# A change to a kernel

A Trainium2 kernel in raw Bass. Each change is traced through the code before it is run; then its result is given, and at the end why.

## The inputs

From the reference program:

~~~python
kernel_name = 'mk_seq_preln_d1_jaxref_r4_b359d8'
~~~

The reference program's inputs, by name, type and shape:

~~~text
L0_attn_x: float32 [16, 512, 256]
L0_attn_W_attn: float32 [256, 768]
L0_attn_b_attn: float32 [768]
L0_attn_W_proj: float32 [256, 256]
L0_attn_b_proj: float32 [256]
L0_ffn_ln_scale: float32 [256]
L0_ffn_ln_bias: float32 [256]
L0_ffn_gate_w: float32 [8, 256]
L0_ffn_Wg: float32 [8, 256, 512]
L0_ffn_Wu: float32 [8, 256, 512]
L0_ffn_Wd: float32 [8, 512, 256]
L0_ffn_sWg: float32 [256, 512]
L0_ffn_sWu: float32 [256, 512]
L0_ffn_sWd: float32 [512, 256]
~~~

## The kernel

This version passes the check below. Parts that the changes do not touch are left out, as marked.

~~~python
from contextlib import ExitStack
import numpy as np
import concourse.bass as bass
from concourse import mybir
F32 = mybir.dt.float32
F32R = mybir.dt.float32r
F16 = mybir.dt.float16
BF16 = mybir.dt.bfloat16
I32 = mybir.dt.int32
ALU = mybir.AluOpType
ACT = mybir.ActivationFunctionType
AX_X = mybir.AxisListType.X
RMAX = bass.bass_isa.ReduceOp.max
P = 128
BEFORE_MAX = 38
EPS = 1e-5
X_SCALE = 2048.0
# ... lines 18 to 23 stand in the diff
    def link(self, engine, instruction):
        instruction.then_inc(self.sem, 1)
        self.n += 1
        engine.wait_ge(self.sem, self.base + self.n)
def some(value):
    return not isinstance(value, int) or value > 0
def build(nc, x, w_attn, b_attn, w_proj, b_proj, ln_scale, ln_bias, gate_w, Wg, Wu, Wd, sWg, sWu, sWd, rope, out):
    NTOK, C = x.shape
# ... lines 32 to 35 left out
    HD = C // H
# ... lines 37 to 40 left out
    E = Wg.shape[0]
    HID = Wg.shape[2]
    TILES = NTOK // P
    BLOCKS = (2 * NTOK + E * (P - 1)) // P
    BLOCKS += BLOCKS % 2
    CC, HC = C // P, HID // P
    WG, WU, WD = 0, 2 * CC * HID, 4 * CC * HID
    SLOT = 4 * CC * HID + 2 * HC * C
    def scratch(name, shape, dt):
        return nc.dram_tensor(name, shape, dt, kind="Internal").ap()
    x1_d = scratch("x1_d", (NTOK, C), F32)
    xhl_d = scratch("xhl_d", (NTOK + P, 2 * C), F16)
    tok_d = scratch("tok_d", (P * BLOCKS, 2), I32)
    xv = x.rearrange("(b t p) c -> b p t c", t=NT, p=P)
    x1v = x1_d.rearrange("(b j t p) c -> b j p t c", j=2, t=2, p=P)
    xhlv = xhl_d[0:NTOK].rearrange("(b j t p) c -> b j p t c", j=2, t=2, p=P)
    with ExitStack() as ctx:
        def sb(name, shape, dt):
            return ctx.enter_context(nc.sbuf_tensor(name, shape, dt))
# ... lines 60 to 73 left out
        one = sb("one", [P, 1], F32)
# ... lines 75 to 95 left out
        wal = sb_a("wal", [P, 2, 3 * C], F32R)
        wp = sb_a("wp", [P, 2, C], F32)
# ... lines 98 to 103 left out
        rope_t = early[:, 9 * C:15 * C].rearrange("p (a k n) -> p a k n", a=2, k=3)
        x_in = sb_a("x_in", [P, 2, NT, C], F32)
        xn = sb_a("xn", [P, NT, C], F32)
# ... lines 107 to 112 left out
        qkh = sb_a("qkh", [P, 4, T], F16)
        qkl = sb_a("qkl", [P, 4, T], F16)
        q_op = sb_a("q_op", [P, H // 2, T], F16)
        k_op = sb_a("k_op", [P, H, T], F16)
# ... lines 117 to 121 left out
        y = sb_a("y", [P, 2, C], F32)
        y_t = sb_a("y_t", [P, 2, 2, P], F32)
        xres = sb_a("xres", [P, NT, C], F32)
        x1 = sb_a("x1", [P, 2, 2, C], F32)
        st6b = sb_a("st6b", [P, 2, 6], F32)
        mvb = sb_a("mvb", [P, 2, 2], F32)
        rstdb = sb_a("rstdb", [P, 2], F32)
        xf = sb_a("xf", [P, 2, C], F32)
        xhl = sb_a("xhl", [P, 2, 2, 2, C], F16)
# ... lines 131 to 143 stand in the diff
        xtl = spare[:, 4 * 4 * 2 * C:4 * 4 * 2 * C + 2 * 2 * 2 * CC * P].rearrange(
            "p (a t c n) -> p a t c n", a=2, t=2, c=2 * CC)
        zero_h = sb("zero_h", [P, 2 * C], F16)
        ones_b = sb("ones_b", [P, P], BF16)
# ... lines 148 to 159 left out
        iota_b = sb("iota_b", [1, BLOCKS], F32)
        incl = sb("incl", [P, E, TILES], F32)
        zeros = sb("zeros", [P, TILES], F32)
        nblk = sb("nblk", [P, 4, E], F32)
        slot_f = sb("slot_f", [P, 2, TILES], F32)
        slot_i = sb("slot_i", [P, 2, TILES], I32)
        row_i = sb("row_i", [P, 3, 2, TILES], I32)
        dest_i = sb("dest_i", [P, TILES, 2], I32)
        tok_w = sb("tok_w", [P, TILES, 2, 2], I32)
        tok_rows = sb("tok_rows", [P, BLOCKS, 2], I32)
        no_tok = sb("no_tok", [P, BLOCKS, 2], I32)
        row_w = sb("row_w", [P, BLOCKS], F32)
# ... lines 172 to 181 stand in the diff
        ps_r = bank[6:8]
        names = ("k_zeroed const_in w_in x_in0 x_in1 res_in ops0 ops1 ops2 ops3 "
                 "pool_const attn_w qk_topped biascols scales_done "
                 "xn_done shift_done xnT_in xh_done xl_done qk_in qkh_done qkl_done v_in v_done "
                 "s_in max_done m_in m_done t_in exp_done sel_done pv_in o_done "
# ... lines 187 to 197 stand in the diff
        ops_in = [S[f"ops{g}"] for g in range(4)]
        x_loaded = [S["x_in0"], S["x_in1"]]
        x1_stored = [S["x1_out0"], S["x1_out1"]]
        xhl_stored = [S["xhl_out0"], S["xhl_out1"]]
# ... lines 202 to 224 left out
        def batches(engine, body, link=None, links=0):
            full = dict(cur=True, prev=True, prev2=True, nxt=True, nxt2=True)
# ... lines 227 to 229 left out
            before = link.n if link else 0
            with engine.Fori(0, LOOPS) as i:
                if link:
                    link.base = i * links
                body(2 * i + 3, 1, **full)
                body(2 * i + 4, 0, **full)
            if link:
                assert link.n - before == links, link.n - before
                link.base, link.n = 0, before + LOOPS * links
            body(NB - 3, 1, **full)
            body(NB - 2, 0, **{**full, "nxt2": False})
# ... lines 241 to 247 stand in the diff
        lrow_loaded = [S[f"lrow_in{k}"] for k in range(4)]
        LQ = TILES // 4
        LOGITS_END = LQ // 2
# ... lines 251 to 254 left out
        N_SH = TILES
        N_ALL = TILES + BLOCKS
        def shared_blocks(engine, body, beside=None, first=None, second=None, middle=None, link=None, links=0):
            for n in range(4):
                body(n, n % 2, n // 2, n > 0, True)
            with engine.Fori(2, LOGITS_END // 2) as i:
# ... lines 261 to 266 left out
            before = link.n if link else 0
            with engine.Fori(0, E // 2) as i:
                if link:
                    link.base = i * links
# ... lines 271 to 274 left out
            if link:
                assert link.n - before == links, link.n - before
                link.base, link.n = 0, before + E // 2 * links
# ... lines 278 to 282 left out
            with engine.Fori(0, E // 2 - 1) as i:
# ... lines 284 to 288 left out
            for k in range(4):
                n = TILES - 4 + k
                body(n, n % 2, n // 2, True, False)
                if second:
                    for m in pieces[k]:
# ... lines 294 to 305 stand in the diff
                                                   None, ALU.bitwise_and))
            link.link(dve, nc.vector.reciprocal(inv[:, r], top[:, r]))
            link.link(dve, nc.vector.tensor_scalar(wsc[:, r], inv[:, r], 2.0 ** 14, None, ALU.mult))
        def scale_columns(dve, link, r):
            power_scale(dve, link, r)
            nc.vector.tensor_scalar(silu_s[:, r:r + 1], top[:, r, 0:1], 2.0 ** -25, None, ALU.mult)
            nc.vector.tensor_scalar(h_s[:, r:r + 1], inv[:, r, 0:1], 2.0 ** -28, None, ALU.mult)
            link.link(dve, nc.vector.scalar_tensor_tensor(out=y_s[:, r:r + 1], in0=top[:, r, 0:1],
                                                          scalar=2.0 ** -11, in1=top[:, r, 1:2],
                                                          op0=ALU.mult, op1=ALU.mult))
            link.link(dve, nc.vector.tensor_tensor(y_s[:, r:r + 1], y_s[:, r:r + 1], top[:, r, 2:3], ALU.mult))
            nc.vector.tensor_copy(wsc[:, r, 3:4], wsc[:, r, 0:1]).then_inc(S["wlo_done" if r == 0 else "top_in"], 1)
        MATS = ((WG, CC * HID), (WU, CC * HID), (WD, HC * C))
        block = ctx.enter_context(nc.Block())
        @block.sync
        def _(sp):
            def load_x(b, par):
                sp.dma_start(x_in[:, par], xv[b]).then_inc(x_loaded[par], 16)
            def load_group(n, g):
                j = g // 2
                sp.wait_ge(S["qkl_done"], 4 * n + 2 * j + 2)
                sp.sem_inc(S["sp_passed"], 1)
                if some(4 * UN * n + UN * (g + 1) - 4 * UN):
                    sp.wait_ge(S["t_in"], 4 * UN * n + UN * (g + 1) - 4 * UN)
                    sp.sem_inc(S["sp_passed"], 1)
# ... lines 331 to 341 left out
            sp.dma_start(wa[0:1, 2, :], b_attn.unsqueeze(0)).then_inc(S["w_in"], 16)
            sp.dma_start(cs[:], rope.unsqueeze(0).broadcast_to([P, 2, 256])).then_inc(S["w_in"], 16)
            load_x(0, 0)
            load_x(1, 1)
            sp.dma_start(bvb[:], b_attn[2 * C:].unsqueeze(0).broadcast_to([P, C])).then_inc(S["const_in"], 16)
            sp.dma_start(bpb[:], b_proj.unsqueeze(0).broadcast_to([P, C])).then_inc(S["const_in"], 16)
# ... lines 348 to 351 left out
            sp.dma_start(gate_t[:], gate_w).then_inc(S["misc_in"], 16)
            sp.dma_start(lns[:, 0], ln_scale).then_inc(S["misc_in"], 16)
            sp.dma_start(lns[:, 1], ln_bias).then_inc(S["misc_in"], 16)
            sp.wait_ge(S["scales_done"], 1)
            for k, (src, n) in enumerate(((sWg, HID), (sWu, HID), (sWd, C))):
                sp.dma_start(shared_raw[:, k * CC * HID:(k + 1) * CC * HID].rearrange("p (c n) -> p c n", n=n),
                             src.rearrange("(c p) n -> p c n", p=P)).then_inc(S["shw_in"], 16)
            def store_half(b, j):
                sp.wait_ge(S["lo_done"], 2 * b + j + 1)
                sp.sem_inc(S["sp_passed"], 1)
# ... lines 362 to 364 left out
            def body(b, par, cur, prev, prev2, nxt, nxt2):
                if nxt2:
                    sp.wait_ge(S["xn_done"], b + 1)
                    sp.sem_inc(S["sp_passed"], 1)
                    load_x(b + 2, par)
                if prev:
                    if some(2 * (b - 1)):
                        sp.wait_ge(S["x1_done"], 2 * (b - 1))
                        sp.sem_inc(S["sp_passed"], 1)
                    sp.dma_start(xres[:], xv[b - 1]).then_inc(S["res_in"], 16)
                if cur:
                    load_group(b, 2)
                if prev2:
                    store_half(b - 2, 1)
                if cur:
                    load_group(b, 3)
                if nxt:
                    load_group(b + 1, 0)
                    load_group(b + 1, 1)
                if prev:
                    store_half(b - 1, 0)
                if not cur:
                    store_half(b - 1, 1)
# ... lines 388 to 391 left out
            def rows(n, par):
                if some(n - 1):
                    sp.wait_ge(S["xT_in"], n - 1)
                    sp.sem_inc(S["sp_passed"], 1)
                sp.dma_start(xrow[:, par], xhl_d[bass.ds(n * P, P), :]).then_inc(row_loaded[par], 16)
            def residual_rows(n, par):
                if some(n - 1):
                    sp.wait_ge(S["y_out"], n - 1)
                    sp.sem_inc(S["sp_passed"], 1)
                sp.dma_start(x1t[:, par], x1_d[bass.ds(n * P, P), :]).then_inc(x1_loaded[par], 16)
            def logit_rows(q, buf):
                if some(2 * q - 6):
                    sp.wait_ge(S["lxT_in"], 2 * q - 6)
                    sp.sem_inc(S["sp_passed"], 1)
# ... lines 406 to 414 left out
            sp.wait_ge(S["bconst"], 1)
            sp.dma_start(tok_d.rearrange("(p n) o -> p (n o)", p=P), no_tok[:].rearrange("p n o -> p (n o)")
                         ).then_inc(S["zero_st"], 16)
            sp.dma_start(xhl_d[NTOK:, :], zero_h[:]).then_inc(S["spare_st"], 16)
            sp.dma_start(out[NTOK:, :], zero_h[:].bitcast(F32)).then_inc(S["spare_st"], 16)
            def body(n, par, half, prev, with_logits):
                if not isinstance(n, int) or n < TILES - 2:
                    rows(n + 2, par)
                if not isinstance(n, int) or n < TILES - 1:
                    residual_rows(n + 1, 1 - par)
                if prev:
                    sp.wait_ge(S["y_out"], n)
                    sp.sem_inc(S["sp_passed"], 1)
                    sp.dma_start(out[bass.ds((n - 1) * P, P), :], ysb[:, 1 - par]).then_inc(y_stored[1 - par], 16)
                if with_logits:
                    logit_rows(2 * n + 4, 2 * par)
                    logit_rows(2 * n + 5, 2 * par + 1)
            def load_matrix(e, k):
                if some(48 * e + 16 * k):
                    sp.wait_ge(S["w_exp"], 48 * e + 16 * k)
                    sp.sem_inc(S["sp_passed"], 1)
# ... lines 436 to 438 left out
                sp.dma_start(dst.rearrange("p o (c n) -> p (o c) n", n=w.shape[2]), w).then_inc(S["w_exp"], 16)
# ... lines 440 to 460 left out
            for n in range(TILES - 4, TILES):
                if n == TILES - 1:
                    sp.wait_ge(scattered[0], 16 * TILES)
                    sp.wait_ge(scattered[1], 16 * TILES)
                    sp.dma_start(tok_rows[:].rearrange("p n o -> p (n o)"), tok_d.rearrange("(p n) o -> p (n o)", p=P)
                                 ).then_inc(S["rows_in"], 16)
                body(n, n % 2, 0, True, False)
            n = TILES - 1
            sp.wait_ge(S["y_out"], n + 1)
            sp.dma_start(out[n * P:(n + 1) * P, :], ysb[:, n % 2]).then_inc(y_stored[n % 2], 16)
        @block.gpsimd
        def _(pool):
# ... lines 473 to 484 left out
            nc.gpsimd.affine_select(out=mask[:], in_=mask[:], compare_op=ALU.is_ge, fill=MASKED, base=0,
                                    pattern=[[-1, P]], channel_multiplier=1).then_inc(S["pool_const"], 1)
# ... lines 487 to 490 left out
            nc.gpsimd.affine_select(out=k_sel, in_=k_sel, compare_op=ALU.not_equal, fill=-SHIFT_UNIT, base=0,
                                    pattern=[[0, NG], [-1, GH], [0, T]],
                                    channel_multiplier=1).then_inc(S["pool_const"], 1)
            pool.wait_ge(S["pool_const"], 5)
            def input_rstd(n):
                pool.wait_ge(S["var_done"], n + 1)
                pool.sem_inc(S["pool_passed"], 1)
# ... lines 498 to 502 left out
            def residual_rstd(bp, j):
                pool.wait_ge(S["varb_done"], 2 * bp + j + 1)
                pool.sem_inc(S["pool_passed"], 1)
                nc.gpsimd.tensor_tensor(rstdb[:], mvb[:, :, 1], neghalf[:, 0:2],
                                        ALU.pow).then_inc(S["rstdb_done"], 1)
            def select(G, u, half):
                pool.wait_ge(S["exp_done"], UN * G + u + 1)
                pool.sem_inc(S["pool_passed"], 1)
# ... lines 511 to 517 left out
                nc.gpsimd.affine_select(out=v, in_=v, compare_op=ALU.is_ge, fill=0.0, base=0, pattern=pat,
                                        channel_multiplier=-1).then_inc(S["sel_done"], 1)
            def body(b, par, cur, prev, prev2, nxt, nxt2):
                for g in range(NG):
                    G = 4 * b + g
                    has1 = (cur or g < 1) and (prev or g >= 1)
                    has2 = (cur or g < 2) and (prev or g >= 2)
                    for s in range(UN):
                        if s >= LAG - UN and has1:
                            select(G - 1, s + UN - LAG, (g - 1) % 2)
                        elif s < LAG - UN and has2:
                            select(G - 2, s + 2 * UN - LAG, g % 2)
                        if prev:
                            for t in range(NT):
                                if (g, s) == X_BIAS[t]:
                                    if t == 0:
                                        pool.wait_ge(S["const_in"], 48)
                                        pool.wait_ge(S["res_in"], 16 * b)
                                        pool.sem_inc(S["pool_passed"], 1)
                                    last = nc.gpsimd.tensor_tensor(xres[:, t], xres[:, t], bpb[:], ALU.add)
                                    if t == NT - 1:
                                        last.then_inc(S["xb_done"], 1)
                        if nxt2:
                            if (g, s) == RSTD:
                                input_rstd(b + 2)
                        for j, bp, there in layernorm_of(b, prev, prev2):
                            if there and (g, s) == RSTD_B[j]:
                                residual_rstd(bp, j)
                        if not cur and (g, s) == PREP_TOP:
                            pool.wait_ge(S["gprep"], 1)
                            nc.gpsimd.partition_all_reduce(top[:, 1:3, :], top[:, 1:3, :], P, RMAX
                                                           ).then_inc(S["topped"], 1)
                if not cur:
                    residual_rstd(b - 1, 1)
# ... lines 552 to 558 left out
            nc.gpsimd.iota(no_tok[:, :, 0], [[0, BLOCKS]], base=NTOK, channel_multiplier=1).then_inc(S["bconst"], 1)
            nc.gpsimd.memset(ones_b[:], 1.0)
            nc.gpsimd.memset(zeros[:], 0.0)
            nc.gpsimd.iota(iota_e[:], [[1, E]], base=0, channel_multiplier=0, allow_small_or_imprecise_dtypes=True)
            nc.gpsimd.iota(iota_j[:], [[P, TILES]], base=0, channel_multiplier=0,
                           allow_small_or_imprecise_dtypes=True)
            for k in range(2):
                nc.gpsimd.iota(tok_w[:, :, k, 0], [[P, TILES]], base=0, channel_multiplier=1)
# ... lines 567 to 572 stand in the diff
            pool.wait_ge(S["route_var"], 1)
            nc.gpsimd.tensor_tensor(rvar[:, 1], rvar[:, 0], rhalf[:], ALU.pow).then_inc(S["route_rstd"], 1)
            pool.wait_ge(S["zero_st"], 16)
            pool.wait_ge(S["slots_done"], 1)
            pool.wait_ge(S["weights_done"], 1)
            def scatter(t, par, i):
                if some(32 * i):
                    pool.wait_ge(scattered[par], 32 * i)
                    pool.sem_inc(S["pool_passed"], 1)
                nc.gpsimd.tensor_copy(to_col[:, par], dest_i[:, bass.ds(t, 1), :].rearrange("p o k -> p (o k)"))
                nc.gpsimd.tensor_copy(tw_col[:, par], tok_w[:, bass.ds(t, 1)].rearrange("p o k w -> p (o k w)")
                                      ).then_inc(S["scol"], 1)
                pool.wait_ge(S["scol"], t + 1)
                pool.sem_inc(S["pool_passed"], 1)
                for k in range(2):
                    pool.indirect_dma_start(
                        out=tok_d, out_offset=bass.IndirectOffsetOnAxis(ap=to_col[:, par, k:k + 1], axis=0),
                        in_=tw_col[:, par, 2 * k:2 * k + 2], in_offset=None).then_inc(scattered[par], 16)
            for par in range(2):
                scatter(par, par, 0)
            with pool.Fori(1, BEFORE_MAX // 2) as i:
                for par in range(2):
                    scatter(2 * i + par, par, i)
            pool.wait_ge(S["wmax_done"], 3 * E)
            nc.gpsimd.partition_all_reduce(top[:, 0, 0:3], run3[:], P, RMAX).then_inc(S["topped"], 1)
            with pool.Fori(BEFORE_MAX // 2, TILES // 2) as i:
                for par in range(2):
# ... lines 600 to 643 stand in the diff
                if t == 0:
                    act.wait_ge(S["shift_done"], n + 1)
                    if some(2 * n):
                        act.wait_ge(S["xnT_in"], 2 * n)
                last = nc.scalar.activation(xn[:, t], x_in[:, par, t], ACT.Identity, bias=shift[:, t:t + 1],
                                            scale=rstd[:, t:t + 1])
# ... lines 650 to 675 left out
            def exponentials(G, u, half):
# ... lines 677 to 679 left out
                nc.scalar.activation(prob[:, half, u, :], ps_t[u % 2][:], ACT.Exp,
                                     scale=exp_scale[:]).then_inc(S["exp_done"], 1)
# ... lines 682 to 687 left out
            def body(b, par, cur, prev, prev2, nxt, nxt2):
                for g in range(NG):
# ... lines 690 to 692 left out
                    for s in range(UN):
                        if s == M_ROWS and has1:
                            act.wait_ge(S["m_in"], G)
                            pair = 2 * ((g - 1) % 4)
                            nc.scalar.activation(
                                q_op[96:96 + GH, pair:pair + 2, :],
                                ps_m[0:GH, :].unsqueeze(1).broadcast_to([GH, 2, T]),
                                ACT.Copy, scale=1.0 / SHIFT_UNIT).then_inc(S["m_done"], 1)
# ... lines 701 to 734 left out
                        if not cur and (g, s) in PREP_HIGH:
# ... lines 736 to 738 left out
                            nc.scalar.activation(wsh[:, off:off + n], shared_raw[:, off // 2:off // 2 + n], ACT.Copy,
                                                 scale=wsc[:, 1, m:m + 1]).then_inc(S["shsplit_done"], 1)
# ... lines 741 to 748 left out
            def silu(n, par, r):
                act.wait_ge(S["g_in"], n + 1)
                if some(n - 1):
                    act.wait_ge(S["h_done"], n - 1)
                nc.scalar.activation(sg[:, par], ps_g[:], ACT.Silu, scale=silu_s[:, r:r + 1]
                                     ).then_inc(S["sg_done"], 1)
# ... lines 755 to 759 left out
            def shared(n, par, half, prev, with_logits):
                if prev:
                    high(n - 1)
                silu(n, par, 1)
# ... lines 764 to 766 left out
            def second(e, k):
                off, n = MATS[k]
                act.wait_ge(S["wlo_done"], 3 * e + 1)
                nc.scalar.activation(wbuf[:, bass.ds(e * SLOT + off, n)],
                                     wraw[:, bass.ds(e + 1, 1), off // 2:off // 2 + n],
                                     ACT.Copy, scale=wsc[:, 0, k:k + 1]).then_inc(S["whi_done"], 1)
# ... lines 773 to 776 left out
                    nc.scalar.activation(m12[:, 3], m12[:, 2], ACT.Exp).then_inc(S["exp_out"], 1)
            shared_blocks(act, shared, beside, second=second)
            high(N_SH - 1)
# ... lines 780 to 800 stand in the diff
            def stats(n, par, j):
                if j == 0:
                    dve.wait_ge(x_loaded[par], 8 * n + 16 - 8 * par)
# ... lines 804 to 809 left out
            def variance(n):
                dve.wait_ge(S["stats_taken"], n + 1)
                dve.sem_inc(S["dve_passed"], 1)
# ... lines 813 to 815 left out
                nc.vector.tensor_scalar(mv[:, :, 1], mv[:, :, 1], EPS, None,
                                        ALU.add).then_inc(S["var_done"], 1)
            def input_shift(n):
                dve.wait_ge(S["rstd_done"], n + 1)
                nc.vector.scalar_tensor_tensor(out=shift[:], in0=mv[:, :, 0], scalar=-1.0, in1=rstd[:],
                                               op0=ALU.mult, op1=ALU.mult).then_inc(S["shift_done"], 1)
# ... lines 822 to 825 left out
            def qk_low(n, i, src=ps_q):
                dve.wait_ge(S["qkh_done"], 4 * n + i + 1)
                nc.vector.scalar_tensor_tensor(out=qkl[:, i, :], in0=src[:], scalar=bcol[:, i:i + 1],
                                               in1=qkh[:, i, :], op0=ALU.add,
# ... lines 830 to 917 left out
            def divide(bp, q):
# ... lines 919 to 924 left out
                nc.vector.tensor_tensor(y[:, q % 2].rearrange("p (h d) -> p h d", d=HD), ov[:, :, 0:HD],
                                        rec[:, q % 2].unsqueeze(2).broadcast_to([P, H, HD]),
                                        ALU.mult).then_inc(S["y_done"], 1)
# ... lines 928 to 941 left out
            def residual_variance(bp, j):
                dve.wait_ge(S["x1_taken"], 2 * bp + j + 1)
                dve.sem_inc(S["dve_passed"], 1)
# ... lines 945 to 948 left out
                nc.vector.tensor_scalar(mvb[:, :, 1], mvb[:, :, 1], EPS, None,
                                        ALU.add).then_inc(S["varb_done"], 1)
# ... lines 951 to 965 left out
            def prepare_maxima():
                dve.wait_ge(S["shw_in"], 48)
                dve.wait_ge(S["misc_in"], 48)
# ... lines 969 to 992 left out
            def prepare_low(m):
                off, n = MATS[m]
                dve.wait_ge(S["shsplit_done"], m + 1)
                nc.vector.scalar_tensor_tensor(out=wsh[:, off + n:off + 2 * n],
                                               in0=shared_raw[:, off // 2:off // 2 + n],
                                               scalar=wsc[:, 1, m:m + 1], in1=wsh[:, off:off + n],
                                               op0=ALU.mult, op1=ALU.subtract).then_inc(S["gprep"], 1)
# ... lines 1000 to 1057 left out
            def step(instruction):
                link.link(dve, instruction)
# ... lines 1060 to 1078 left out
            def choose():
                V.tensor_tensor(sel[:], oh[:, 0], oh[:, 1], ALU.add).then_inc(S["sel_ready"], 1)
                step(V.tensor_tensor(tmp[:], lg[:], per_tile(m12[:, 0]), ALU.subtract))
                V.tensor_tensor(m12[:, 2], m12[:, 1], m12[:, 0], ALU.subtract).then_inc(S["exp_in"], 1)
            def weigh():
# ... lines 1084 to 1090 left out
                V.tensor_tensor(tok_w[:, :, 0, 1].bitcast(F32), rw[:, 1], rw[:, 0], ALU.mult)
                V.tensor_tensor(tok_w[:, :, 1, 1].bitcast(F32), rw[:, 2], rw[:, 0], ALU.mult
                                ).then_inc(S["weights_done"], 1)
            def count():
                dve.wait_ge(S["ranks_in"], 1)
                totals = ps_r[1][:].rearrange("p (t e) -> p e t", e=E)
                for e in range(E):
                    last = V.tensor_tensor_scan(out=incl[:, e], data0=totals[:, e], data1=zeros[:], initial=0.0,
                                                op0=ALU.add, op1=ALU.add)
                step(last)
            def count_blocks():
                cmp = lg2[:].rearrange("p t e -> p (t e)").rearrange("p (e t) -> p e t", e=E)
                step(V.tensor_tensor(cmp, incl[:, :, TILES - 1:TILES].broadcast_to([P, E, TILES]),
                                     iota_j[:].unsqueeze(1).broadcast_to([P, E, TILES]), ALU.is_gt))
                step(V.tensor_reduce(nblk[:, 0], cmp, AX_X, ALU.add))
                step(V.tensor_tensor_scan(out=nblk[:, 1], data0=nblk[:, 0], data1=zeros[:, 0:E], initial=0.0,
                                          op0=ALU.add, op1=ALU.add))
                step(V.tensor_tensor(nblk[:, 2], nblk[:, 1], nblk[:, 0], ALU.subtract))
                step(V.tensor_scalar(nblk[:, 3], nblk[:, 2], float(P), None, ALU.mult))
            def rows_in_order():
                step(V.tensor_tensor(lg[:], inclt, ps_r[1][:].rearrange("p (t e) -> p t e", e=E), ALU.subtract))
                step(V.tensor_tensor(lg[:], lg[:], ranks, ALU.add))
                step(V.tensor_tensor(lg[:], lg[:], per_expert(nblk[:, 3]), ALU.add))
            def place():
                for k in range(2):
                    step(V.tensor_tensor(lg2[:], oh[:, k], lg[:], ALU.mult))
                    step(V.tensor_reduce(slot_f[:, k], lg2[:], AX_X, ALU.add))
                step(V.tensor_copy(slot_i[:], slot_f[:]))
                V.tensor_scalar(row_i[:, 0], slot_i[:], P - 1, None, ALU.bitwise_and)
                step(V.tensor_scalar(row_i[:, 1], slot_i[:], 7, None, ALU.logical_shift_right))
                V.scalar_tensor_tensor(out=dest_i[:].rearrange("p t k -> p k t"), in0=row_i[:, 0],
                                       scalar=float(BLOCKS), in1=row_i[:, 1],
                                       op0=ALU.mult, op1=ALU.add).then_inc(S["slots_done"], 1)
            def experts_of_blocks():
                step(V.tensor_tensor(blk_cmp[:], iota_b[:].unsqueeze(2).broadcast_to([1, BLOCKS, E - 1]),
# ... lines 1126 to 1132 stand in the diff
            dve.wait_ge(S["bconst"], 2)
            step(V.tensor_scalar(rvar[:, 0], var_all[:], EPS, None, ALU.add))
            step(V.reciprocal(rvar[:, 1], rvar[:, 0]))
            step(V.tensor_tensor(rvar[:, 0], rvar[:, 1], var_all[:], ALU.mult))
            V.tensor_scalar(rvar[:, 0], rvar[:, 0], EPS, None, ALU.add).then_inc(S["route_var"], 1)
# ... lines 1138 to 1143 left out
            def take_rows(n, par):
                dve.wait_ge(S["xT_in"], n + 1)
                if some(n - 1):
                    dve.wait_ge(S["u_in"], n - 1)
                nc.vector.tensor_copy(xt[:, par].rearrange("p c n -> p (c n)"), ps_x16[:, 0:2 * C]
                                      ).then_inc(S["xt_done"], 1)
# ... lines 1150 to 1154 left out
            def hidden(n, par, r):
                dve.wait_ge(S["u_in"], n + 1)
                dve.wait_ge(S["sg_done"], n + 1)
                if some(n):
                    dve.wait_ge(S["hT_in"], n)
                nc.vector.scalar_tensor_tensor(out=hb[:], in0=ps_u[:], scalar=h_s[:, r:r + 1], in1=sg[:, par],
                                               op0=ALU.mult, op1=ALU.mult).then_inc(S["h_done"], 1)
            def result(n, par, half):
                dve.wait_ge(S["yp_in"], n + 1)
                if some(16 * half):
                    dve.wait_ge(y_stored[par], 16 * half)
                dve.wait_ge(x1_loaded[par], 16 * half + 16)
                nc.vector.scalar_tensor_tensor(out=ysb[:, par], in0=ps_z[:, 0:C], scalar=y_s[:, 1:2],
                                               in1=x1t[:, par], op0=ALU.mult, op1=ALU.add
                                               ).then_inc(S["y_out"], 1)
            def shared(n, par, half, prev, with_logits):
# ... lines 1171 to 1177 left out
                if not isinstance(n, int) or n < TILES - 1:
                    take_rows(n + 1, 1 - par)
                if prev:
                    result(n - 1, 1 - par, half - 1 if par == 0 else half)
            def first(e, k):
                dve.wait_ge(S["w_exp"], 48 * e + 48)
                off, n = MATS[k]
                link.link(dve, nc.vector.tensor_reduce(
                    top[:, 0, k:k + 1], wraw[:, bass.ds(e + 1, 1), off // 2:off // 2 + n].rearrange(
                        "p o n -> p (o n)"), AX_X, ALU.max, apply_absolute_value=True))
                link.link(dve, nc.vector.tensor_tensor(run3[:, k:k + 1], run3[:, k:k + 1], top[:, 0, k:k + 1],
                                                       ALU.max))
                nc.vector.sem_inc(S["wmax_done"], 1)
            def second(e, k):
                off, n = MATS[k]
                dve.wait_ge(S["whi_done"], 3 * e + k + 1)
                nc.vector.scalar_tensor_tensor(
                    out=wbuf[:, bass.ds(e * SLOT + (off + n), n)],
                    in0=wraw[:, bass.ds(e + 1, 1), off // 2:off // 2 + n].rearrange("p o n -> p (o n)"),
                    scalar=wsc[:, 0, k:k + 1], in1=wbuf[:, bass.ds(e * SLOT + off, n)],
                    op0=ALU.mult, op1=ALU.subtract).then_inc(S["wlo_done"], 1)
            take_rows(0, 0)
# ... lines 1200 to 1202 left out
            AFTER = {8: route_logits, 9: lambda: largest(0, lg), 10: lambda: one_hot(0),
                     11: lambda: largest(1, lg2), 12: lambda: one_hot(1), 13: choose, 15: weigh, 16: count,
# ... lines 1205 to 1208 left out
            shared_blocks(dve, shared, beside, first, second, middle, link, 12)
            low(N_SH - 1)
            result(N_SH - 1, (N_SH - 1) % 2, (N_SH - 1) // 2)
# ... lines 1212 to 1223 stand in the diff
        @block.tensor
        def _(pe):
            def transpose_xn(n, c, out=None):
# ... lines 1227 to 1390 left out
            def body(b, par, cur, prev, prev2, nxt, nxt2):
                for g in range(NG):
                    G = 4 * b + g
                    has1 = (cur or g < 1) and (prev or g >= 1)
                    has2 = (cur or g < 2) and (prev or g >= 2)
                    for s in range(UN):
                        if cur:
                            scores(b, G, g, s)
                        if s == MAXIMA and has1:
                            maxima(b, G, g)
                        if s >= LAG - UN and has1:
                            shifted(G - 1, (g - 1) % 4, s + UN - LAG)
                        elif s < LAG - UN and has2:
                            shifted(G - 2, (g - 2) % 4, s + 2 * UN - LAG)
                        if has2 and s in MIX:
                            mix(G - 2, (g - 2) % 4, par if g >= 2 else 1 - par, b if g >= 2 else b - 1,
                                MIX.index(s))
                        if nxt:
                            for c in range(2):
                                if (g, s) == XN_T[c]:
                                    transpose_xn(b + 1, c)
                            for i in range(4):
                                if (g, s) == QK[i]:
                                    project_qk(b + 1, i)
                            for j in range(2):
                                if (g, s) == V_PROJ[j]:
                                    project_v(b + 1, j)
                        if prev:
                            for q in range(NT):
                                if (g, s) == O_T[q]:
                                    transpose_o(b - 1, 1 - par, q)
                            for j in range(2):
                                if (g, s) == Y_T[j]:
                                    transpose_y(b - 1, j)
                                if (g, s) == PROJ[j]:
                                    project_out(b, b - 1, j, not cur)
                        if not cur and (g, s) == PREP_SUM:
                            pe.wait_ge(S["top_in"], 2)
                            for k in range(2):
                                for c in range(CC):
                                    last = nc.tensor.matmul(bank[0][:, E * k:E * (k + 1)], ones_f[:],
                                                            gs_t[:, CC * k + c], start=(c == 0), stop=(c == CC - 1))
                            last.then_inc(S["gsum"], 1)
# ... lines 1434 to 1449 left out
            def logits(n, p):
                h = p % 2
                pe.wait_ge(S[f"lxt_done{h}"], 2 * n + (p // 2 + 1))
                for t in range(2):
                    last = products(ps_l[:, bass.ds((8 * n + (2 * p + t)) * E, E)],
                                    [((xtl[:, h, t, c, :], xtl[:, h, t, CC + c, :]),
                                      (gate_hl[:, 0, c, :], gate_hl[:, 1, c, :])) for c in range(CC)])
                last.then_inc(S["lg_in"], 1)
            def weights(w, off, k, n, size):
# ... lines 1459 to 1470 stand in the diff
                return xt[:, par, c, :], xt[:, par, CC + c, :]
            def gate(n, par, w):
                pe.wait_ge(S["xt_done"], n + 1)
# ... lines 1474 to 1489 left out
            def down(n, w):
                pe.wait_ge(S["hl_done"], n + 1)
                if some(n):
                    pe.wait_ge(S["y_out"], n)
                products(ps_z[:, 0:C], [((hth[:, k, :], htl[:, k, :]), weights(w, WD, k, C, HC * C))
                                        for k in range(HC)]).then_inc(S["yp_in"], 1)
            def shared(n, par, half, prev, with_logits):
# ... lines 1497 to 1510 left out
                if not isinstance(n, int) or n < TILES - 1:
                    transpose_rows(n + 1, 1 - par, row_loaded, half + par)
# ... lines 1513 to 1529 left out
            transpose_hidden(N_SH - 1)
            down(N_SH - 1, None)
            pe.wait_ge(S["wlo_done"], 3 * E + 1)
            pe.wait_ge(S["blk_done"], 1)
            offset = [pe.alloc_register("offset_even"), pe.alloc_register("offset_odd")]
# ... lines 1535 to 1541 stand in the diff
                gate(n, par, begin)
                up(n, par, begin)
                if prev:
# ... lines 1545 to 1551 stand in the diff
            transpose_rows(N_SH, 0, row_gathered, 0)
            routed_blocks(pe, routed)
            transpose_hidden(N_ALL - 1)
            down(N_ALL - 1, at(offset[(N_ALL - 1) % 2]))
def rope_table(heads, hd):
# ... lines 1557 to 1559 left out
    return np.concatenate([k * np.float32(hd ** -0.5), k], axis=1)
# ... lines 1561 to 1578 left out
    out = nc.dram_tensor("out_x", (rows + P, shape[-1]), F32, kind="ExternalOutput").ap()
# ... lines 1580 to 1582 left out
~~~

## The check

Each version is built for the chip and then run in the instruction-level simulator with its race detector on. The run must end, and the outputs must be finite and agree with the reference within bounds. A version can fail by a data race, a semaphore race, a deadlock, NaN or inf, wrong values, a read of memory that it has not written, or a refusal by the build. The simulator fills memory that was never written with NaN and refuses most reads of bytes that still belong to an earlier tile.

## Change 1, to the kernel above

~~~diff
--- before.py
+++ after.py
@@ -18,6 +18,7 @@
 SHIFT_UNIT = 32768.0
 MASKED = -1e30
 DVE_LINKS = 18
+ROWS_AHEAD = 4
 class Count:
     def __init__(self, sem):
         self.sem, self.base, self.n = sem, 0, 0
@@ -131,13 +132,13 @@
         ctx_a.close()
         wbuf = sb("wbuf", [P, (E + 1) * SLOT], F16)
         wraw = wbuf[:].bitcast(F32).rearrange("p (s n) -> p s n", s=E + 1)
-        xrow = sb("xrow", [P, 2, 2 * C], F16)
+        xrow = sb("xrow", [P, ROWS_AHEAD, 2 * C], F16)
         xt = sb("xt", [P, 2, 2 * CC, P], F16)
         sg = sb("sg", [P, 2, HID], F32)
         hb = sb("hb", [P, HID], F32)
         hth = sb("hth", [P, HC, P], F16)
         htl = sb("htl", [P, HC, P], F16)
-        ysb = sb("ysb", [P, 2, C], F32)
+        ysb = sb("ysb", [P, ROWS_AHEAD, C], F32)
         x1t = sb("x1t", [P, 2, C], F32)
         spare = wbuf[:, (E - 1) * SLOT:]
         lrow = spare[:, 0:4 * 4 * 2 * C].rearrange("p (a t n) -> p a t n", a=4, t=4)
@@ -172,10 +173,11 @@
         blk_cmp = sb("blk_cmp", [1, BLOCKS, E - 1], F32)
         blk_f = sb("blk_f", [1, BLOCKS], F32)
         blk_off = sb("blk_off", [1, BLOCKS], I32)
+        blk_new = sb("blk_new", [1, BLOCKS, E - 1], F32)
+        blk_turn = sb("blk_turn", [1, BLOCKS], F32)
+        blk_wait = sb("blk_wait", [1, BLOCKS], I32)
         to_col = sb("to_col", [P, 2, 2], I32)
         tw_col = sb("tw_col", [P, 2, 4], I32)
-        ga_col = sb("ga_col", [P, 2, 1], I32)
-        ad_col = sb("ad_col", [P, 2, 1], I32)
         ps_g, ps_u, ps_h, ps_x, ps_z, ps_l = bank[0], bank[1], bank[2], bank[3], bank[4], bank[5]
         ps_x16 = ps_x[:].bitcast(F16)
         ps_lx = [bank[k][:].bitcast(F16) for k in (6, 7)]
@@ -187,11 +189,11 @@
                  "ot_in y_done yT_in yT_done pr_in x1_done xb_done "
                  "var_done rstd_done varb_done rstdb_done xf_done hi_done lo_done "
                  "x1_out0 x1_out1 xhl_out0 xhl_out1 dve_link pool_link "
-                 "shw_in shsplit_done misc_in bconst row_in0 row_in1 rowg0 rowg1 x1t_in0 x1t_in1 w_exp "
+                 "shw_in shsplit_done misc_in bconst row_in0 row_in1 rowg0 rowg1 rowg2 rowg3 x1t_in0 x1t_in1 w_exp "
                  "xT_in xt_done g_in sg_done u_in h_done hT_in hh_done hl_done yp_in y_out "
                  "y_st0 y_st1 lg_in top_in topped wmax_done whi_done wlo_done gprep gsum "
                  "stats_taken x1_taken scol route_var route_rstd exp_in exp_out sel_ready ranks_in slots_done "
-                 "zero_st scat0 scat1 rows_in blk_done gcol acol y_added spare_st "
+                 "zero_st scat0 scat1 rows_in blk_done added0 added1 added2 added3 spare_st "
                  "lrow_in0 lrow_in1 lrow_in2 lrow_in3 lxT_in lxt_done0 lxt_done1 row_w_done "
                  "weights_done pool_passed sp_passed dve_passed").split()
         S = {n: sem(n) for n in names}
@@ -241,7 +243,8 @@
             body(NB - 1, 1, **{**full, "nxt2": False, "nxt": False})
             body(NB, 0, cur=False, prev=True, prev2=True, nxt=False, nxt2=False)
         row_loaded = [S["row_in0"], S["row_in1"]]
-        row_gathered = [S["rowg0"], S["rowg1"]]
+        row_gathered = [S[f"rowg{k}"] for k in range(ROWS_AHEAD)]
+        y_added = [S[f"added{k}"] for k in range(ROWS_AHEAD)]
         y_stored = [S["y_st0"], S["y_st1"]]
         x1_loaded = [S["x1t_in0"], S["x1t_in1"]]
         scattered = [S["scat0"], S["scat1"]]
@@ -294,12 +297,12 @@
                         second(E - 2 + m // 3, m % 3)
         def routed_blocks(engine, body):
             for k in range(4):
-                body(N_SH + k, k % 2, (N_SH + k) // 2, k > 0, True)
-            with engine.Fori(0, BLOCKS // 2 - 3) as i:
-                for k in range(2):
-                    body(2 * i + (N_SH + 4 + k), k, i + (N_SH // 2 + 2), True, True)
-            for k in range(2):
-                body(N_ALL - 2 + k, k, N_ALL // 2 - 1, True, k == 0)
+                body(N_SH + k, k, 0, k > 0, True)
+            with engine.Fori(1, BLOCKS // 4 - 1) as i:
+                for k in range(4):
+                    body(4 * i + (N_SH + k), k, i, True, True)
+            for k in range(4):
+                body(N_ALL - 4 + k, k, BLOCKS // 4 - 1, True, k < 3)
         def power_scale(dve, link, r):
             link.link(dve, nc.vector.tensor_scalar(top[:, r], top[:, r], 1e-9, None, ALU.max))
             link.link(dve, nc.vector.tensor_scalar(top[:, r].bitcast(I32), top[:, r].bitcast(I32), 0x7F800000,
@@ -567,6 +570,8 @@
             link.link(pool, nc.gpsimd.memset(before_b[:], 1.0))
             link.link(pool, nc.gpsimd.affine_select(out=before_b[:], in_=before_b[:], compare_op=ALU.is_gt,
                                                     fill=0.0, base=0, pattern=[[1, P]], channel_multiplier=-1))
+            nc.gpsimd.iota(blk_turn[:], [[16, BLOCKS // ROWS_AHEAD], [0, ROWS_AHEAD]], base=0, channel_multiplier=0,
+                           allow_small_or_imprecise_dtypes=True)
             nc.gpsimd.iota(iota_b[:], [[1, BLOCKS]], base=0, channel_multiplier=0,
                            allow_small_or_imprecise_dtypes=True).then_inc(S["bconst"], 1)
             pool.wait_ge(S["bconst"], 2)
@@ -600,44 +605,41 @@
                     scatter(2 * i + par, par, i)
             pool.wait_ge(S["rows_in"], 16)
             pool.wait_ge(S["spare_st"], 32)
-            def gather(n, par):
-                pool.wait_ge(S["xT_in"], n - 1)
-                pool.sem_inc(S["pool_passed"], 1)
-                nc.gpsimd.tensor_copy(ga_col[:, par, :], tok_rows[:, bass.ds(n - N_SH, 1), 0]
-                                      ).then_inc(S["gcol"], 1)
-                pool.wait_ge(S["gcol"], n - (N_SH - 1))
+            pool.wait_ge(S["blk_done"], 1)
+            def gather(k):
+                used = N_SH + k - ROWS_AHEAD + 1
+                pool.wait_ge(S["xT_in"], max(used, N_SH))
                 pool.sem_inc(S["pool_passed"], 1)
                 pool.indirect_dma_start(
-                    out=xrow[:, par], out_offset=None, in_=xhl_d,
-                    in_offset=bass.IndirectOffsetOnAxis(ap=ga_col[:, par, :], axis=0),
-                ).then_inc(row_gathered[par], 16)
-            def add(n, par):
-                nc.gpsimd.tensor_copy(ad_col[:, par, :], tok_rows[:, bass.ds(n - N_SH, 1), 0]
-                                      ).then_inc(S["acol"], 1)
-                pool.wait_ge(S["acol"], n - (N_SH - 1))
-                pool.sem_inc(S["pool_passed"], 1)
-                if some(n - N_SH):
-                    pool.wait_ge(S["y_added"], 16 * (n - N_SH))
+                    out=xrow[:, k % ROWS_AHEAD], out_offset=None, in_=xhl_d,
+                    in_offset=bass.IndirectOffsetOnAxis(ap=tok_rows[:, k, 0:1], axis=0),
+                ).then_inc(row_gathered[k % ROWS_AHEAD], 16)
+            def add(k):
+                if k > 1:
+                    pool.wait_ge(y_added[(k - 2) % ROWS_AHEAD], 16 * ((k - 2) // ROWS_AHEAD) + 16)
                     pool.sem_inc(S["pool_passed"], 1)
-                pool.wait_ge(S["y_out"], n + 1)
+                if k > 0:
+                    before = 16
+                    if k > ROWS_AHEAD:
+                        before = pool.value_load(blk_wait[0:1, k - 1:k], min_val=16, max_val=16 * BLOCKS)
+                    pool.wait_ge(y_added[(k - 1) % ROWS_AHEAD], before)
+                    pool.sem_inc(S["pool_passed"], 1)
+                pool.wait_ge(S["y_out"], N_SH + k + 1)
                 pool.sem_inc(S["pool_passed"], 1)
                 pool.indirect_dma_start(
-                    out=out, out_offset=bass.IndirectOffsetOnAxis(ap=ad_col[:, par, :], axis=0),
-                    in_=ysb[:, par], in_offset=None, compute_op=ALU.add).then_inc(S["y_added"], 16)
-            for n in range(N_SH, N_SH + 4):
-                gather(n, n % 2)
+                    out=out, out_offset=bass.IndirectOffsetOnAxis(ap=tok_rows[:, k, 0:1], axis=0),
+                    in_=ysb[:, k % ROWS_AHEAD], in_offset=None, compute_op=ALU.add
+                ).then_inc(y_added[k % ROWS_AHEAD], 16)
+            for k in range(ROWS_AHEAD - 1):
+                gather(k)
             for par in range(2):
                 pool.wait_ge(y_stored[par], 16 * (TILES // 2))
-            for n in range(N_SH, N_SH + 2):
-                gather(n + 4, n % 2)
-                add(n, n % 2)
-            with pool.Fori(0, BLOCKS // 2 - 3) as i:
-                for par in range(2):
-                    gather(2 * i + (N_SH + 6 + par), par)
-                    add(2 * i + (N_SH + 2 + par), par)
-            for n in range(N_ALL - 4, N_ALL):
-                add(n, n % 2)
-            pool.wait_ge(S["y_added"], 16 * BLOCKS)
+            for k in range(BLOCKS):
+                if k + ROWS_AHEAD - 1 < BLOCKS:
+                    gather(k + ROWS_AHEAD - 1)
+                add(k)
+            for k in range(ROWS_AHEAD):
+                pool.wait_ge(y_added[k], 16 * (BLOCKS // ROWS_AHEAD))
         @block.scalar
         def _(act):
             def normalise(n, par, t):
@@ -780,21 +782,21 @@
             act.wait_ge(S["row_w_done"], 1)
             for par in range(2):
                 act.wait_ge(y_stored[par], 16 * (TILES // 2))
-            def result(n, par):
+            def result(n, slot, turn):
                 act.wait_ge(S["yp_in"], n + 1)
-                if some(n - N_SH - 1):
-                    act.wait_ge(S["y_added"], 16 * (n - (N_SH + 1)))
-                nc.scalar.activation(ysb[:, par], ps_z[:, 0:C], ACT.Copy, scale=row_w[:, bass.ds(n - N_SH, 1)]
+                if some(turn):
+                    act.wait_ge(y_added[slot], 16 * turn)
+                nc.scalar.activation(ysb[:, slot], ps_z[:, 0:C], ACT.Copy, scale=row_w[:, bass.ds(n - N_SH, 1)]
                                      ).then_inc(S["y_out"], 1)
-            def routed(n, par, half, prev, nxt):
+            def routed(n, slot, turn, prev, nxt):
                 if prev:
                     high(n - 1)
-                silu(n, par, 0)
+                silu(n, slot % 2, 0)
                 if prev:
-                    result(n - 1, 1 - par)
+                    result(n - 1, (slot - 1) % ROWS_AHEAD, turn if slot else turn - 1)
             routed_blocks(act, routed)
             high(N_ALL - 1)
-            result(N_ALL - 1, (N_ALL - 1) % 2)
+            result(N_ALL - 1, (BLOCKS - 1) % ROWS_AHEAD, BLOCKS // ROWS_AHEAD - 1)
         @block.vector
         def _(dve):
             link = Count(S["dve_link"])
@@ -1126,7 +1128,14 @@
                                      nblk[0:1, 1, 0:E - 1].unsqueeze(1).broadcast_to([1, BLOCKS, E - 1]),
                                      ALU.is_ge))
                 step(V.tensor_reduce(blk_f[:], blk_cmp[:], AX_X, ALU.add))
-                V.tensor_scalar(blk_off[:], blk_f[:], float(SLOT), None, ALU.mult).then_inc(S["blk_done"], 1)
+                step(V.tensor_scalar(blk_off[:], blk_f[:], float(SLOT), None, ALU.mult))
+                step(V.tensor_scalar(blk_f[:], iota_b[:], 1.0, None, ALU.add))
+                step(V.tensor_tensor(blk_new[:], blk_f[:].unsqueeze(2).broadcast_to([1, BLOCKS, E - 1]),
+                                     nblk[0:1, 1, 0:E - 1].unsqueeze(1).broadcast_to([1, BLOCKS, E - 1]),
+                                     ALU.is_equal))
+                step(V.tensor_reduce(blk_f[:], blk_new[:], AX_X, ALU.max))
+                V.scalar_tensor_tensor(out=blk_wait[:], in0=blk_f[:], scalar=16.0, in1=blk_turn[:],
+                                       op0=ALU.mult, op1=ALU.add).then_inc(S["blk_done"], 1)
             dve.wait_ge(S["lo_done"], 2 * NB)
             for stored in (*x1_stored, *xhl_stored):
                 dve.wait_ge(stored, 16 * NB)
@@ -1212,12 +1221,12 @@
             dve.wait_ge(S["rows_in"], 16)
             nc.vector.tensor_scalar(row_w[:], tok_rows[:, :, 1].bitcast(F32), y_s[:, 0:1], None, ALU.mult
                                     ).then_inc(S["row_w_done"], 1)
-            def routed(n, par, half, prev, nxt):
+            def routed(n, slot, turn, prev, nxt):
                 if prev:
                     low(n - 1)
-                hidden(n, par, 0)
+                hidden(n, slot % 2, 0)
                 if nxt:
-                    take_rows(n + 1, 1 - par)
+                    take_rows(n + 1, 1 - slot % 2)
             take_rows(N_SH, 0)
             routed_blocks(dve, routed)
             low(N_ALL - 1)
@@ -1459,12 +1468,12 @@
                 if w is None:
                     return wsh[:, off + k * n:off + (k + 1) * n], wsh[:, off + size + k * n:off + size + (k + 1) * n]
                 return (wbuf[:, bass.ds(w + (off + k * n), n)], wbuf[:, bass.ds(w + (off + size + k * n), n)])
-            def transpose_rows(n, par, arrived, count):
-                pe.wait_ge(arrived[par], 16 * count + 16)
+            def transpose_rows(n, slot, arrived, count):
+                pe.wait_ge(arrived[slot], 16 * count + 16)
                 if some(n):
                     pe.wait_ge(S["xt_done"], n)
                 for c in range(2 * CC):
-                    last = nc.tensor.transpose(ps_x16[:, P * c:P * (c + 1)], xrow[:, par, P * c:P * (c + 1)],
+                    last = nc.tensor.transpose(ps_x16[:, P * c:P * (c + 1)], xrow[:, slot, P * c:P * (c + 1)],
                                                ident_h[:])
                 last.then_inc(S["xT_in"], 1)
             def x_pair(par, c):
@@ -1535,7 +1544,8 @@
             offset_down = pe.alloc_register("offset_down")
             def at(register):
                 return pe.snap(register, min_val=0, max_val=(E - 1) * SLOT)
-            def routed(n, par, half, prev, nxt):
+            def routed(n, slot, turn, prev, nxt):
+                par = slot % 2
                 if prev:
                     transpose_hidden(n - 1)
                 begin = at(offset[par])
@@ -1545,7 +1555,8 @@
                     pe.reg_mov(offset_down, offset[1 - par])
                 if nxt:
                     pe.reg_load(offset[1 - par], blk_off[0:1, bass.ds(n - (N_SH - 1), 1)])
-                    transpose_rows(n + 1, 1 - par, row_gathered, half + (par - N_SH // 2))
+                    transpose_rows(n + 1, (slot + 1) % ROWS_AHEAD, row_gathered,
+                                   turn if slot < ROWS_AHEAD - 1 else turn + 1)
                 if prev:
                     down(n - 1, at(offset_down))
             pe.reg_load(offset[0], blk_off[0:1, 0:1])
~~~

### Trace

1. The hunks, in order.
 - `ROWS_AHEAD = 4` is added.
 - `xrow` and `ysb` grow from 2 to 4 slots.
 - `blk_new`, `blk_turn` and `blk_wait` appear; `ga_col` and `ad_col` go.
 - Semaphores `rowg2`, `rowg3` and `added0..3` come; `gcol`, `acol` and `y_added` go as names.
 - `row_gathered` and `y_added` become lists of four.
 - `routed_blocks` steps by four, passing slot and turn.
 - GpSimd gets an iota into `blk_turn`, then a gather/add sequence unrolled over `BLOCKS`, with a `value_load`ed wait.
 - ScalarE `result`, VectorE `routed` and `experts_of_blocks`, and PE `transpose_rows` and `routed` take the new slots.

2. Block count. `BLOCKS = (2 * NTOK + E * (P - 1)) // P` equals 2·TILES + floor(127E/128) = 2·TILES + E − 1 for E up to 128. `E // 2` loops over pairs, which points to an even E. The value is then odd, and `BLOCKS += BLOCKS % 2` gives 2·TILES + E. `LQ = TILES // 4` points to TILES divisible by 4. `BLOCKS // 4` is therefore exact when E is a multiple of 4. E itself is `Wg.shape[0]`. E = 8 with TILES = 64 would give 136 blocks and fill `ps_r[1]` with exactly 512 words. With that, the Fori runs i = 1..32 and the tail has turn 33: 4 + 128 + 4 = 136 bodies.

3. Gather slots. `gather(k)` waits `xT_in >= max(N_SH + k - 3, N_SH)`.
 - For k = 0, 1, 2 this is N_SH, so every shared transpose has left `xrow`.
 - For k = 4, slot 0, the wait is N_SH + 1, the count after block 0's transpose.
 - For k = 135, slot 3, it is N_SH + 132, the count after block 131.
 - PE waits `arrived[slot]` at 16·turn + 16, or at turn + 1 when it wraps from slot 3 to slot 0. Block 4 waits `rowg0 >= 32`, two gathers.
 
 The data path closes. At k = 3, `gather(3)` is issued before `add(0)` and waits only N_SH, so no cycle forms. At k = 4, `gather(4)` precedes `add(1)` and needs one routed transpose, which PE performs without any add.

4. ScalarE `result`. Block m = 4i + s writes `ysb[:, s]` after `y_added[s] >= 16 * turn`.
 - Block 4 is written in the body with slot 1, turn 1: slot 0, turn 1, wait 16, so `add(0)` is complete.
 - Block 3 is written from slot 0, turn 1: slot 3, turn 0, a wait on 0 inside the loop, which is met.
 - Block 135 ends with slot 3 and turn 33, needing 528 = 33 adds.
 
 Each slot is drained before reuse. Slots 0 and 1 were also stored by sync, and `y_stored` is waited first.

5. Does any add wait meet ambiguous increments? `add(k)` waits on `y_added[(k-1) % 4]` with 16·((k−1)//4), plus 16 when flagged. `add(k-5)`, on the same slot as `add(k-1)`, was completed before `ysb` was rewritten for block k−1, and `add(k-1)` waited for that `y_out`. The unflagged value is thus already settled, and the flagged value needs all 16 increments of `add(k-1)`. The Trainium skill's DMA page warns about two in-flight DMAs sharing a semaphore; here each slot's semaphore has only one in flight. This closes.

6. The VectorE chain. `blk_f` is read for `blk_off`, rewritten as iota + 1, compared into `blk_new`, and reduced back into `blk_f`. Every instruction but the last goes through `step`, which waits on completion. `blk_done` moves to the last, so `blk_off` is complete as well when PE passes. `blk_turn` is written by the iota just before `iota_b` on GpSimd; both use partition 0, one core, and VectorE waits `bconst` 2. Both Pool `value_load` and PE loads follow `blk_done`. The `links` assertion of 12 equals 2 links × 3 matrices × 2 parities from `first`; `experts_of_blocks` is placed in left-out lines.

7. Meaning of the flag. `blk_wait[j] = 16 * (j // 4) + 16 * flag[j]`, where flag[j] is 1 if j + 1 equals one of the cumulative counts `nblk[0:1, 1, 0:E - 1]`. So `add(k)` waits fully for `add(k-1)` only when block k starts the region of one of experts 1..E−1. `add(k-2)` is always waited for in full. For k up to 4, `before = 16` is the full wait. Inside one expert the token rows are distinct, so two overlapping adds touch different rows of `out`. Is this so for every adjacent pair?

8. Padding rows. `no_tok` is filled with `base=NTOK, channel_multiplier=1`, so an unscattered slot on partition p targets row NTOK + p of `out`. An expert's padding lies only in its last block. For experts 0..E−2, the next block is flagged. After expert E−1, the cumulative count is excluded by `0:E - 1`, and no later block index is flagged.

9. Do blocks exist past expert E−1? At most 2·TILES + E − 1 blocks are used, against 2·TILES + E, so at least one is unused.
 - If exactly one is unused, every expert's count is 1 modulo 128. The last used block then has 127 padding rows, and the unused block adds to the same rows.
 - If two or more are unused, the last two blocks are entirely padding, both adding to rows NTOK..NTOK+127.
 - An empty expert E−1 can make the first unused block flagged, but then at least two are unused, and the next pair is unflagged.
 
 For every routing some pair (k−1, k) shares `out` rows with only the weaker wait.

10. Does another wait order that pair? Take k = 135 with blocks 134 and 135 unused. `add(135)` waits `y_added[1]` for block 133, then `y_added[2] >= 16 * 33` = 528, which is met by blocks 2..130 before block 134's add begins. It then waits `y_out` for block 135. That `y_out` follows `result` on slot 3, whose wait concerns block 131. PE and VectorE take no wait on the adds. No path leads from the completion of `add(134)` to the issue of `add(135)`. The DMA page says the same queue does not order two DMAs, and that an accumulate beside another on the same bytes can lose a write. The removed code had `S["y_added"], 16 * (n - N_SH)`, which serialised exactly this.

11. Would the accesses count as a conflict? `scatter` already keeps several indirect writes to `tok_d` in flight: k = 0 and 1 in one call, and the two parities. That version passes with distinct rows, so whole-tensor conflict on an indirect target is not how it is judged. Whether indirect targets are tracked by row or not at all is not shown by the printed lines. If they are tracked, both accumulates hit the same DRAM bytes unordered.

12. Remaining places. The indirect offset `tok_rows[:, k, 0:1]` is a per-partition column like `to_col[:, par, k:k + 1]`, written before `rows_in`. About 131 unrolled `value_load`s may consume registers; their recycling is not shown. `xrow` and `ysb` growth plus `blk_new` is of the order of 8 KiB if C = 256, and the total cannot be formed. Numerically, the spare rows receive only padding results, so wrong values in the token rows are not expected.

13. Weighing. Slots, counts and semaphores close. The one fault traced is the missing full wait between trailing padding blocks, present for every routing in this formula: an unordered pair of accumulating DMAs on the spare rows of `out`. The forecast is a data race; the main route to a pass is indirect destinations not being compared row by row.

Verdict before the run: it fails with a data race (chance of passing: 39 in 100).

### Result

The version failed with a data race.

~~~text
RaceCondition: Single-core race (core 0)
READ(out_x) without proper synchronization with prior op WRITE(out_x) that updates added2 to 528, but this READ only waited on added2 >= 512. Both are SDMA packets (numbered per (queue, engine) ring, over the whole run, in the order their producers registered them): prior is packet #392 on SWDGE queue 0 (qPoolDynamic) engine 8; current is packet #394 on SWDGE queue 0 (qPoolDynamic) engine 8: same ring (engine 8), but no packet from #392 up to (not including) #394 carries DMB, and a bit on the later packet itself orders nothing before it. Remedy: DMB on the earlier packet (or one between them)  [cut]
Prior Instruction I-6408 :  PL DMACopy out=[dt.float32@out_x_set:[[256, 8320], [1, 256]]] in=[dt.float32@ysb_set+512:[[1024, 128], [1, 256]], dt.int32@tok_rows_set+260:[[272, 128], [1, 1]], R[Pool_last_index_6406]] queue=qPoolDynamic mode=Copy oob_is_err=True cce_op=AluOpType.add single_packet=False ant_dge_precooked=False  update:S[added2]+=16
Current Instruction I-6431 :  PL DMACopy out=[dt.float32@out_x_set:[[256, 8320], [1, 256]]] in=[dt.float32@ysb_set+768:[[1024, 128], [1, 256]], dt.int32@tok_rows_set+262:[[272, 128], [1, 1]], R[Pool_last_index_6429]] queue=qPoolDynamic mode=Copy oob_is_err=True cce_op=AluOpType.add single_packet=False ant_dge_precooked=False  update:S[added3]+=16
~~~

## Trying a fix

Steps 9 and 10 found this fault. Prior `tok_rows_set+260`, `added2` to 528, is `add(130)`; current `tok_rows_set+262`, waiting only for 512, is `add(131)`. Both likely reach the spare padding rows. The repair must supply the full wait before every possible all-padding block.

~~~diff
--- before.py
+++ after.py
@@ -620,6 +620,6 @@
                     pool.sem_inc(S["pool_passed"], 1)
                 if k > 0:
-                    before = 16
-                    if k > ROWS_AHEAD:
+                    before = 16 * ((k - 1) // ROWS_AHEAD) + 16
+                    if ROWS_AHEAD < k < 2 * TILES:
                         before = pool.value_load(blk_wait[0:1, k - 1:k], min_val=16, max_val=16 * BLOCKS)
                     pool.wait_ge(y_added[(k - 1) % ROWS_AHEAD], before)
~~~

The experts hold 2 * NTOK slots, so at least 2 * TILES = 128 blocks are used, and no block before 128 is all padding. From k = 128 every add waits fully for its predecessor; `add(131)` now waits for 528. Earlier adds keep the loaded wait, which flags expert boundaries. No space or semaphore is added. The awaited increments depend only on earlier adds, so no cycle arises. The remaining risk is a hidden fault in blocks 131 to 135. Chance of passing: 90 in 100.

The patched version passed the check.

The run confirms that the full waits close the reported race in the simulator; the patched version was not run on a chip. The patch cures the fault and keeps overlap inside an expert up to block 127. It gives up that overlap from block 128 on, even where such a block still belongs to an expert with distinct token rows. Flags in `blk_wait` that also test the total block count would keep it there.

## Why change 1 failed

The rule comes from the Trainium skill's DMA page: sharing a queue does not order a DMA's read behind an earlier DMA's write of the same bytes, and an accumulate can lose another accumulate's write there. The order that a kernel author has is a wait for the earlier one's full increment. Before the change, the wait for `16 * (n - N_SH)` on the single `y_added` put every add after the completion of all earlier ones.

On a chip (not run) an addition could be lost, but only in the spare rows. If `zero_h` is zero, as its name suggests (its fill is left out), the addends there are likely zero, so visible harm is not settled.

The trace in hindsight. The forecast was right, and steps 9 and 10 decided it.

Step 9 is false in "every expert's count is 1 modulo 128". The shapes in the message give NTOK 8192 and 136 blocks, and with an even E that makes E = 8. Eight such counts would sum to 8 modulo 128, yet 2·NTOK is a multiple of 128. With 135 blocks used, padding totals 7·128 = 896, and the last expert has at least 896 − 7·127 = 7 padding rows, not necessarily 127. The conclusion survives, since the unused block covers all the spare rows. Step 8's statement that no later block index is flagged fails where expert E−1 is empty, as step 9 itself notes.

Step 2 guessed E and TILES; the message confirms TILES, and its 136 blocks confirm E = 8 given an even E. Step 11's doubt is settled: indirect accumulates are compared, likely by row, since the reported pair is 130 and 131 and no earlier pair with the weaker wait was reported.

To carry over. When a full serialisation of accumulating DMAs is relaxed to waits at group boundaries, check the end of the last group and the unused trailing blocks, whose padding may target the same destination rows.
